# Layer norm, masked cross-attention, and prototype-routed low-rank expert layer

A Trainium2 kernel in raw Bass, and a series of changes to it. Each change is traced through the code, then its result is given.

The first part, `weave`, runs 256 attention units, 32 for each of eight batches, while the tensor engine also projects the keys, values and queries of the following batch in 16 tiles that alternate between two PSUM accumulators. Every engine walks the same unit numbers `w` in its own instruction stream, and semaphores such as `acc_ready` (one increment for each finished tile) and `rsum_wide_ready` (one for each `widen`) order the streams against each other. Scores go through bias, exponential with the row extreme, transposes and a weighted sum; outside the first four key tiles, each operand of the projections is split into a high and a low part and multiplied in three passes. In the last two batches GpSimd reuses the projection weight buffers `w_hi` and `w_lo` for twelve new weight chunks at the units in `CHUNKS_AT`, and splits the stored attention rows for the output projection. A second part, `finish`, applies the routed experts.

## The inputs

The reference program's inputs, by name, type and shape:

~~~text
x: float32 [8, 224, 512]
ctx_1024: float32 [8, 750, 512]
fside_1xSxS2_0: float32 [1, 224, 750]
mask_BxS2_bk0: bool [8, 750]
L0_xattn_in_proj_w: float32 [1536, 512]
L0_xattn_in_proj_b: float32 [1536]
L0_xattn_out_proj_w: float32 [512, 512]
L0_xattn_out_proj_b: float32 [512]
L0_ffn_prototypes: float32 [32, 512]
L0_ffn_B: float32 [32, 16, 512]
L0_ffn_A: float32 [32, 512, 16]
L0_ffn_bias: float32 [32, 512]
L0_ffn_temp: float32 []
~~~

## The kernel

This version passes the check below. Parts that the changes do not touch are left out, as marked.

~~~python
import itertools
import numpy as np
from contextlib import ExitStack
import concourse.bass as bass
from concourse import mybir
F32 = mybir.dt.float32
F32R = mybir.dt.float32r
U8 = mybir.dt.uint8
ALU = mybir.AluOpType
ACT = mybir.ActivationFunctionType
AX = mybir.AxisListType
P = 128
B, T, E = 8, 224, 512
S = 750
H, D = 16, 32
NP, RK = 32, 16
KT = E // P
HG = P // D
NG = H // HG
TC = 2
TW = T // TC
ST = 6
SW = S // ST
SH = (376, 374)
SO = (0, 376)
UG = HG * TC
UB = H * TC
SCALE = float(D) ** -0.5
EPS = 1e-5
FMAX = float(np.finfo(np.float32).max)
def apart(eng, passed):
    eng.sem_inc(passed, 1)
def layer_norm_stats(nc, eng, x, stats, mv, veps, sem, n, passed):
# ... lines 34 to 36 left out
    eng.wait_ge(sem, n + 2)
    apart(eng, passed)
    for c in range(TC):
        nc.vector.bn_aggr(mv[:, c, :], stats[:, c, :]).then_inc(sem, 1)
    eng.wait_ge(sem, n + 4)
    return nc.vector.tensor_scalar(veps[:, :], mv[:, :, 1], EPS, None, ALU.add)
def rsqrt_refined(nc, eng, sd, veps, r, t, sem, n):
    nc.vector.reciprocal(r[:, :], sd[:, :]).then_inc(sem, 1)
    eng.wait_ge(sem, n + 1)
    nc.vector.tensor_tensor(t[:, 0, :], r[:, :], r[:, :], ALU.mult).then_inc(sem, 1)
    eng.wait_ge(sem, n + 2)
    nc.vector.tensor_tensor(t[:, 1, :], t[:, 0, :], veps[:, :], ALU.mult).then_inc(sem, 1)
    eng.wait_ge(sem, n + 3)
    nc.vector.tensor_scalar(t[:, 2, :], t[:, 1, :], -0.5, 1.5, ALU.mult, ALU.add).then_inc(sem, 1)
    eng.wait_ge(sem, n + 4)
    nc.vector.tensor_tensor(t[:, 3, :], t[:, 2, :], r[:, :], ALU.mult).then_inc(sem, 1)
    eng.wait_ge(sem, n + 5)
def cut(tensor, at, shape):
    flat = tensor[:, :, :].rearrange("p a b -> p (a b)")
    return flat[0:shape[0], at:at + shape[1] * shape[2]].rearrange("p (a b) -> p a b", a=shape[1])
HC = 376
HALF_AT = (0, S - HC)
K_AT = (0, 2)
UNITS = B * UB
BT = ST // 2
NSC = 3
NPB = 3
CHUNKS_AT = (28, 29, 30, 31, UB + 1, UB + 2, UB + 3, UB + 9, UB + 10, UB + 13, UB + 17, UB + 18)
EARLY = 3
OUT_AT = (8, 15, 22)
OUT_UNITS = tuple(tuple(u for u in range(first, first + 7) if u % UG != 1)[0:6] for first in OUT_AT)
SPLITS_AT = {5: 0, 11: 1, 19: 2, 26: 3}
BIASES_AT = {7: 0, 15: 1, 22: 2, 29: 3}
ATTENDED_AT = {2: 0, 9: 1, 17: 2, 24: 3}
MASKED = 2.0 ** 127
BIAS_MAX = 2.0 ** 126
KEYS, VALUES, QUERIES = "keys", "values", "queries"
KEY_TILES = [(KEYS, i) for i in range(2 * NG)]
VALUE_TILES = [(VALUES, s) for s in range(ST)]
QUERY_TILES = [(QUERIES, j) for j in range(NG // 2)]
FIRST_TILES = KEY_TILES + QUERY_TILES + VALUE_TILES
NEXT_TILES = [tile for half in range(2) for pair in itertools.zip_longest(
    KEY_TILES[half * NG:(half + 1) * NG], VALUE_TILES[half * BT:(half + 1) * BT]) for tile in pair if tile]
NEXT_TILES.insert(NG, QUERY_TILES[0])
NEXT_TILES.insert(2 * NG, QUERY_TILES[1])
LATE_TILES = VALUE_TILES[BT:]
LAST_TILES = (KEY_TILES[0:1] + VALUE_TILES[0:1] + KEY_TILES[1:2] + VALUE_TILES[1:2] + QUERY_TILES[0:1] + KEY_TILES[2:5]
              + VALUE_TILES[2:3] + KEY_TILES[5:6] + QUERY_TILES[1:2] + KEY_TILES[6:8] + LATE_TILES)
LATE = 8
NT = len(FIRST_TILES)
HALF_A_TILES = (2 * NG + NG // 2 + 3, 2 * NG)
STEPS = {KEYS: 3 * KT, VALUES: 3 * KT, QUERIES: 6 * KT}
WEIGHT = {KEYS: 171, VALUES: 231, QUERIES: 110}
X_AT = (4, 5)
def tiles_of(b):
    return FIRST_TILES if b == 0 else NEXT_TILES if b < B - 1 else LAST_TILES
def steps_of(b, n):
    return KT if b == 0 and n < NG else STEPS[tiles_of(b)[n][0]]
def tile_ends(b):
    return list(itertools.accumulate(steps_of(b, n) for n in range(NT)))
def tile_count(pos):
    b, n = divmod(pos, NT)
    kind = tiles_of(b)[n][0]
    a_batch = [k for k, i in FIRST_TILES].count(kind)
    return kind, b * a_batch + [k for k, i in tiles_of(b)[0:n + 1]].count(kind)
def step_shares(cost, units):
    share = sum(cost) / len([u for u in range(units) if u % UG != 1])
    cuts, at, given, spent = [], 0, 0.0, 0.0
    for u in range(units):
        given += share if u % UG != 1 else 0.0
        start = at
        while at < len(cost) and spent + cost[at] / 2 <= given:
            spent += cost[at]
            at += 1
        if u == units - 1:
            at = len(cost)
        n = at - start
        cuts.append((start, start + n * 2 // 5, start + n * 13 // 20, at))
    return cuts
def batch_cuts(b):
    cost = [WEIGHT[kind] for kind, i in tiles_of(b) for m in range(STEPS[kind])]
    if b < B - 1:
        return step_shares(cost, UB)
    first = tile_ends(b)[NT - 1 - len(LATE_TILES)]
    late = [tuple(first + n for n in cuts) for cuts in step_shares(cost[first:], LATE)]
    return step_shares(cost[0:first], UB) + late
CUTS = [None] + [batch_cuts(b) for b in range(1, B)]
def pieces_of(w):
    for b in range(1, B):
        u = w - UB * (b - 1)
        if 0 <= u < UB or UB <= u < len(CUTS[b]):
            return b, CUTS[b][u]
    return B - 1, (0,) * 4
def key_staging(b, i):
    return (i % NG, i // NG) if b == 0 else (i % 2, 2 + NG * (b - 1) + i // 2)
def query_staging(b, j):
    return (1 - j, 0) if b == 0 else (0, 2 * b - 1 + j)
def ended(w, *pieces):
    b, cuts = pieces_of(w)
    ends = tile_ends(b)
    return [(b, n) for n in range(NT) for p in pieces if cuts[p] < ends[n] <= cuts[p + 1]]
class Shared:
    def __init__(self, nc, ctx):
        def sb(name, shape, dt=F32):
            return ctx.enter_context(nc.sbuf_tensor(name, shape, dt))
        self.ident = sb("ident", [P, P])
        self.w_hi = [sb(f"w_hi{j}", [P, KT, E], F32R) for j in range(3)]
        self.w_lo = [sb(f"w_lo{j}", [P, KT, E], F32R) for j in range(3)]
        self.ctx_raw = sb("ctx_raw", [P, KT, HC])
        self.kq_parts = sb("kq_parts", [P, 1, 4 * HC + 4 * T])
        self.at_in = cut(self.kq_parts, 0, [P, NG, T])
        self.x_res = cut(self.kq_parts, NG * T, [TW, TC, E])
        self.y2 = cut(self.ctx_raw, 0, [TW, TC, E])
        self.v_first = sb("v_first", [P, ST, E])
        self.x1_first = cut(self.v_first, 0, [TW, EARLY * TC, E])
        self.at_hi = sb("at_hi", [P, KT, T], F32R)
        self.at_lo = sb("at_lo", [P, KT, T], F32R)
        self.bo_row = sb("bo_row", [TW, E])
        self.xb = sb("xb", [TW, TC, E])
        self.at_loaded = ctx.enter_context(nc.semaphore("at_loaded"))
        self.xr_loaded = ctx.enter_context(nc.semaphore("xr_loaded"))
        self.bo_loaded = ctx.enter_context(nc.semaphore("bo_loaded"))
        self.at_hi_ready = ctx.enter_context(nc.semaphore("at_hi_ready"))
        self.at_ready = ctx.enter_context(nc.semaphore("at_ready"))
        self.xb_ready = ctx.enter_context(nc.semaphore("xb_ready"))
        self.o_ready = ctx.enter_context(nc.semaphore("o_ready"))
        self.x1_ready = ctx.enter_context(nc.semaphore("x1_ready"))
        self.y2_ready = ctx.enter_context(nc.semaphore("y2_ready"))
        self.attn_stored = [ctx.enter_context(nc.semaphore(f"attn_stored{p}")) for p in range(2)]
def load_attended(eng, sh, x, attn_t, b, at_loaded, xr_loaded):
    eng.dma_start(sh.at_in, attn_t[b].rearrange("(g p) t -> p g t", p=P)).then_inc(at_loaded, 16)
    eng.dma_start(sh.x_res, x[b].rearrange("(c t) e -> t c e", c=TC)).then_inc(xr_loaded, 16)
def split_attended(eng, sh, part, at_loaded, loads, b, passed):
    hi, lo = part
    eng.wait_ge(at_loaded, 16 * loads)
    apart(eng, passed)
    eng.tensor_scalar(hi[:, :, :], sh.at_in, 1.0, 0.0, ALU.mult, ALU.add).then_inc(sh.at_hi_ready, 1)
    eng.wait_ge(sh.at_hi_ready, b + 1)
    eng.tensor_tensor(lo[:, :, :], sh.at_in, hi[:, :, :].bitcast(F32), ALU.subtract).then_inc(sh.at_ready, 1)
# ... lines 176 to 180 left out
def weave(nc, x, ctx_t, bias, mask, w_in_t, b_in, bv, b_out, scratch, attn_t, w_dram, sh):
    with ExitStack() as ctx:
        def sb(name, shape, dt=F32):
            return ctx.enter_context(nc.sbuf_tensor(name, shape, dt))
        def sem(name):
            return ctx.enter_context(nc.semaphore(name))
        def ps(name, shape):
            return ctx.enter_context(nc.psum_tensor(name, shape, F32))
# ... lines 189 to 191 left out
        NBLK = 3
        MROW = NBLK * D
# ... lines 194 to 223 left out
        nwt = sb("nwt", [TW, 4, TC])
        neg_max = sb("neg_max", [TW, UB])
        sums = sb("sums", [TW, UB])
        rsum = sb("rsum", [TW, UG])
        rsum_wide = sb("rsum_wide", [TW, TC, HG, D])
        rsum_t = sb("rsum_t", [P, T])
# ... lines 230 to 267 left out
        xt_ready = sem("xt_ready")
        acc_ready = sem("acc_ready")
        k_hi_ready = sem("k_hi_ready")
        k_ready = sem("k_ready")
# ... lines 272 to 295 left out
        def _(eng):
            for started in attn_stored:
                eng.sem_inc(started, 1)
            def load_half(b, f):
                eng.dma_start(ctx_raw[:, :, :],
                              ctx_t[b, :, HALF_AT[f]:HALF_AT[f] + HC].rearrange("(k p) s -> p k s", p=P))\
                   .then_inc(ctx_loaded[f], 16)
            def load_x(b):
                eng.dma_start(x_in[:, :, :], x[b].rearrange("(c t) e -> t c e", c=TC)).then_inc(x_loaded, 16)
            def store_tile(b, n):
                kind, i = tiles_of(b)[n]
                if kind == KEYS:
                    f, g = divmod(i, NG)
                    r, n = key_staging(b, i)
                    eng.wait_ge(k_ready, 2 * NG * b + i + 1)
                    for part, src in enumerate((k_hi, k_lo)):
                        eng.dma_start(scratch["k"][b, part, g * P:(g + 1) * P, SO[f]:SO[f] + SH[f]],
                                      src[r][:, 0:SH[f]].bitcast(F32)).then_inc(k_stored[r], 16)
                if kind == QUERIES:
                    r, n = query_staging(b, i)
                    eng.wait_ge(q_ready, 2 * b + i + 1)
# ... lines 317 to 320 left out
            def load_keys(n):
                b, g = divmod(n, NG)
                p = g % 2
                if n >= 2:
                    eng.wait_ge(score_ready, UG * (n - 1))
                r, before = key_staging(b, NG + g)
                eng.wait_ge(k_stored[r], 32 * (before + 1))
# ... lines 328 to 340 left out
            def store_attn(n):
                b, g = divmod(n, NG)
                eng.wait_ge(attn_ready, n + 1)
                eng.dma_start(attn_t[b, g * P:(g + 1) * P, :], attn[n % 2][:, :]).then_inc(attn_stored[n % 2], 16)
# ... lines 345 to 365 left out
            eng.wait_ge(ctx_ready[0], KT)
            eng.wait_ge(acc_ready, NG)
            load_half(1, 0)
            eng.wait_ge(xt_ps_ready, TC)
# ... lines 370 to 380 left out
            for w in range(UNITS + 4):
                b, u = divmod(w, UB)
                for tile in ended(w - 1, 0, 1, 2):
                    store_tile(*tile)
                if u % UG == 6 and w // UG + 2 < B * NG:
                    load_keys(w // UG + 2)
                if u % UG == 3 and w > UG:
                    store_attn(w // UG - 1)
                if b < B - 2:
                    if u == 10:
# ... lines 391 to 398 left out
                if b == B - 1 and u in ATTENDED_AT:
                    n = ATTENDED_AT[u]
                    if n == 0:
                        for r in range(2):
                            eng.wait_ge(k_stored[r], 32 * (2 + NG * (B - 1)))
                        eng.wait_ge(q_stored[0], 32 * (1 + 2 * (B - 1)))
                    else:
                        eng.wait_ge(sh.at_ready, n)
                        eng.wait_ge(sh.xb_ready, n)
# ... lines 408 to 411 left out
        def _(eng):
# ... lines 413 to 416 left out
            def split(b, f, k):
                src = ctx_raw[:, k, :]
                eng.wait_ge(ctx_loaded[f], 16 * b)
                if k == 0:
                    eng.wait_ge(acc_ready, NT * (b - 1) + (HALF_A_TILES[b > 1] if f == 0 else NT))
                eng.tensor_scalar(ctx_hi[f][:, k, :], src, 1.0, 0.0, ALU.mult, ALU.add).then_inc(ctx_hi_done[f], 1)
                eng.wait_ge(ctx_hi_done[f], KT * b + k + 1)
# ... lines 424 to 437 left out
            def split_weights(i):
                j, k = divmod(i, KT)
                eng.wait_ge(wf_loaded[i % 2], 16 * (i // 2 + 1))
                eng.tensor_scalar(w_hi[j][:, k, :], wf_stage[i % 2], 1.0, 0.0, ALU.mult, ALU.add)\
                   .then_inc(wf_hi_done, 1)
                eng.wait_ge(wf_hi_done, i + 1)
                eng.tensor_tensor(w_lo[j][:, k, :], wf_stage[i % 2], w_hi[j][:, k, :].bitcast(F32), ALU.subtract)\
                   .then_inc(wf_lo_done, 1)
            def root(b):
                eng.wait_ge(veps_ready, b + 1)
                eng.tensor_tensor(rstd[:, :], veps[:, :], halves[:, :], ALU.pow).then_inc(root_ready, 1)
            eng.wait_ge(halves_ready, 1)
            root(0)
            eng.wait_ge(mask_loaded, 16)
            eng.tensor_scalar(mask_f[:, 0, :], mask_u8[:, :], MASKED, 0.0, ALU.mult, ALU.add).then_inc(mask_ready, 1)
            root(1)
            for k in range(KT):
                split(1, 0, k)
            for w in range(UNITS):
                b, u = divmod(w, UB)
                if u % UG == 0 and w:
                    widen(w // UG - 1)
                if b < B - 1 and u in (2, 4, 6, 8):
                    split(b + 1, 1, u // 2 - 1)
                if b < B - 2 and u in (20, 22, 24, 26):
                    split(b + 2, 0, u // 2 - 10)
                if b < B - 2 and u == 23:
                    root(b + 2)
                if b == B - 2 and u == 12:
                    eng.wait_ge(ctx_ready[1], KT * B)
                    for i in range(2):
                        load_weights(i)
                since = w - UB * (B - 2)
                if since in CHUNKS_AT:
                    i = CHUNKS_AT.index(since)
                    if i == 0:
                        eng.wait_ge(acc_ready, NT * (B - 1) + LAST_TILES.index(QUERY_TILES[1]) + 1)
                    if i == KT:
                        eng.wait_ge(acc_ready, NT * B - len(LATE_TILES))
                    if i == 2 * KT:
                        eng.wait_ge(acc_ready, NT * B)
                    split_weights(i)
                    if i + 2 < len(w_dram) * KT:
                        load_weights(i + 2)
                if b == B - 1 and u in SPLITS_AT:
                    n = SPLITS_AT[u]
                    if n < 2:
                        eng.wait_ge(acc_ready, NT * B - len(LATE_TILES))
                    else:
                        eng.wait_ge(sh.o_ready, TC * (n - 1))
                    split_attended(eng, sh, at_part[n % 2], sh.at_loaded, n + 1, n, passed)
                if b == B - 1 and u in BIASES_AT:
                    n = BIASES_AT[u]
                    if n == 0:
                        eng.wait_ge(sh.bo_loaded, 16)
                        eng.wait_ge(xt_ps_ready, TC * B)
                    else:
                        eng.wait_ge(sh.x1_ready, TC * n)
                    add_output_bias(eng, sh, sh.xr_loaded, n + 1)
            root(B)
            widen(B * NG - 1)
        @block.scalar
        def _(eng):
            def high_tile(b, n):
                kind, i = tiles_of(b)[n]
                src = acc[n % 2]
                if kind == KEYS:
                    f, g = divmod(i, NG)
                    r, before = key_staging(b, i)
                    if before:
                        eng.wait_ge(k_stored[r], 32 * before)
                    eng.wait_ge(acc_ready, NT * b + n + 1)
                    nc.scalar.activation(k_hi[r][:, 0:SH[f]], src[:, 0:SH[f]], ACT.Identity,
                                         bias=bias_col[:, NG + g:NG + g + 1]).then_inc(k_hi_ready, 1)
                if kind == QUERIES:
                    r, before = query_staging(b, i)
                    if before:
                        eng.wait_ge(q_stored[r], 32 * before)
                    eng.wait_ge(acc_ready, NT * b + n + 1)
                    for m in range(2):
                        g = 2 * i + m
                        nc.scalar.activation(q_hi[r][:, m, :], src[:, m * T:(m + 1) * T], ACT.Identity,
                                             bias=nbq[:, g:g + 1]).then_inc(q_hi_ready, 1)
            def high_x(b, c, src):
                if b and c == 0:
                    eng.wait_ge(acc_ready, NT * (b - 1) + NT)
                eng.wait_ge(xt_ps_ready, TC * b + c + 1)
                nc.scalar.activation(xt_hi[:, :, c * TW:(c + 1) * TW],
                                     src[:, 0:KT * TW].rearrange("p (k t) -> p k t", k=KT),
                                     ACT.Copy).then_inc(xt_hi_ready, 1)
            def exp(w):
                eng.wait_ge(added, w + 1)
                nc.scalar.activation(scores[:, w % NSC, :], scores[:, w % NSC, :], ACT.Exp,
                                     bias=neg_max[:, w % UB:w % UB + 1], scale=-1.0,
                                     accum_out=sums[:, w % UB:w % UB + 1]).then_inc(exp_done, 1)
            def copy(w):
                q, h = divmod(w, HG)
                if h == 0 and q >= NPB:
                    eng.wait_ge(weigh_done, (q - NPB) // TC + 1)
                eng.wait_ge(prob_ready[1], w + 1)
                nc.scalar.activation(probs_sb[q % NPB][0:SW, h * ST + BT:(h + 1) * ST, :],
                                     prob_ps[1][0:SW, 0:BT * TW].rearrange("p (s t) -> p s t", s=BT),
                                     ACT.Copy).then_inc(prob_copied[1], 1)
            def sums_out(n):
                eng.wait_ge(out_ready, n + 1)
                nc.scalar.activation(rsum_t[:, :], out_ps[:, 256:256 + T], ACT.Copy).then_inc(rsum_t_ready, 1)
            def high_queries(k):
                eng.wait_ge(wq_loaded[k], 16)
                nc.scalar.activation(w_hi[0][:, k, :], w_stage[0][:, k, :], ACT.Copy, scale=-SCALE)\
                    .then_inc(wq_hi_ready, 1)
            def high_values(k):
                eng.wait_ge(wv_loaded[k], 16)
                nc.scalar.activation(w_hi[2][:, k, :], w_stage[2][:, k, :], ACT.Copy).then_inc(wv_hi_ready, 1)
# ... lines 551 to 555 left out
            eng.wait_ge(bias_col_loaded, 16)
            for n in range(NT):
                if n == 2 * NG - 1:
                    for c in range(TC):
# ... lines 560 to 582 left out
            for w in range(UNITS + 3):
                b, u = divmod(w, UB)
                if w + 1 < UNITS:
                    exp(w + 1)
                for tile in ended(w - 1, 2) + ended(w, 0):
                    high_tile(*tile)
                if b + 1 < B and u in X_AT:
                    high_x(b + 1, X_AT.index(u), out_ps)
                if w < UNITS:
                    copy(w)
                for tile in ended(w, 1):
                    high_tile(*tile)
                if u % UG == 2 and w > UG:
                    sums_out(w // UG - 1)
        @block.vector
        def _(eng):
            def low_tile(b, n):
                kind, i = tiles_of(b)[n]
                src = acc[n % 2]
                if kind == KEYS:
                    f, g = divmod(i, NG)
                    r, before = key_staging(b, i)
                    eng.wait_ge(k_hi_ready, 2 * NG * b + i + 1)
                    nc.vector.scalar_tensor_tensor(
                        k_lo[r][:, 0:SH[f]], src[:, 0:SH[f]], bias_col[:, NG + g:NG + g + 1],
                        k_hi[r][:, 0:SH[f]].bitcast(F32), ALU.add, ALU.subtract).then_inc(k_ready, 1)
                elif kind == VALUES:
                    if b >= 2:
                        eng.wait_ge(weigh_done, NG * (b - 1))
                    if b == 1:
                        for r in (2, 3):
                            eng.wait_ge(k_stored[r], 64)
                        eng.wait_ge(q_stored[1], 32)
                    eng.wait_ge(acc_ready, NT * b + n + 1)
                    nc.vector.tensor_tensor(v_sb[b % 2][0:SW, i, :], src[0:SW, :], bv_row[:, :], ALU.add)\
                        .then_inc(v_ready, 1)
                else:
                    r, before = query_staging(b, i)
                    eng.wait_ge(q_hi_ready, NG * b + 2 * i + 2)
# ... lines 622 to 633 left out
            def x_stats(b, c):
                eng.wait_ge(x_loaded, 16 * (b + 1))
                nc.vector.bn_stats(stats[:, c, :], x_in[:, c, :]).then_inc(stat_step, 1)
            def x_variance(b):
# ... lines 638 to 640 left out
                eng.wait_ge(stat_step, 2 * TC * (b + 1))
                nc.vector.tensor_scalar(veps[:, :], mv[:, :, 1], EPS, None, ALU.add).then_inc(veps_ready, 1)
            def residual(b, c):
                if c == 0:
# ... lines 645 to 649 left out
            def row_stats(c):
                eng.wait_ge(sh.x1_ready, c + 1)
                nc.vector.bn_stats(stats[:, c, :], sh.x1_first[:, c, :]).then_inc(stat_step, 1)
            def normalise_rows():
                eng.wait_ge(newton_step, 4 * B + 4)
                eng.wait_ge(wf_lo_done, len(w_dram) * KT)
                for c in range(TC):
                    last = nc.vector.tensor_scalar(sh.y2[:, c, :], sh.x1_first[:, c, :], mv[:, c, 0:1],
# ... lines 658 to 669 left out
            def normalise(b, c):
                eng.wait_ge(newton_step, 4 * b + 4)
                nc.vector.tensor_scalar(x_in[:, c, :], x_in[:, c, :], mv[:, c, 0:1], nwt[:, 3, c:c + 1],
                                        ALU.subtract, ALU.mult).then_inc(xn_ready, 1)
# ... lines 674 to 678 left out
            def low_values(k):
                eng.wait_ge(wv_hi_ready, k + 1)
                nc.vector.tensor_tensor(w_lo[2][:, k, :], w_stage[2][:, k, :], w_hi[2][:, k, :].bitcast(F32),
                                        ALU.subtract).then_inc(wv_ready, 1)
            def negate_bias(c):
                eng.wait_ge(bias_loaded, 16)
                nc.vector.tensor_scalar(neg_bias[:, c, :], neg_bias[:, c, :], -1.0, BIAS_MAX, ALU.mult, ALU.min)\
                    .then_inc(bias_ready, 1)
            def add(w):
# ... lines 688 to 691 left out
                nc.vector.tensor_tensor_reduce(
                    out=scores[:, w % NSC, :], in0=score_ps[:, at:at + S], in1=neg_bias[:, w // HG % TC, :],
                    scale=1.0, scalar=FMAX, op0=ALU.add, op1=ALU.min,
                    accum_out=neg_max[:, w % UB:w % UB + 1]).then_inc(added, 1)
            def copy(w):
                q, h = divmod(w, HG)
# ... lines 698 to 703 left out
            def invert(n):
                eng.wait_ge(exp_done, UG * (n + 1))
                if n:
                    eng.wait_ge(rsum_wide_ready, n)
                g = n % NG
                nc.vector.reciprocal(rsum[:, :], sums[:, g * UG:(g + 1) * UG]).then_inc(rsum_ready, 1)
            def output(n):
                eng.wait_ge(rsum_t_ready, n + 1)
# ... lines 712 to 724 left out
            eng.wait_ge(bias_col_loaded, 16)
            nc.vector.tensor_scalar(nbq[:, :], bias_col[:, 0:NG], -SCALE, None, ALU.mult).then_inc(nbq_ready, 1)
            eng.wait_ge(nbq_ready, 1)
            for n in range(NT):
# ... lines 729 to 731 left out
                if n == 2 * NG + 2:
                    eng.wait_ge(bv_loaded, 16)
                if n == NT - 1:
                    eng.wait_ge(bias_ready, TC)
                    eng.wait_ge(wq_ready, KT)
# ... lines 737 to 770 left out
            for w in range(UNITS + 3):
                b, u = divmod(w, UB)
                if w < UNITS:
                    copy(w)
                if u % UG == 0 and w:
                    invert(w // UG - 1)
                for tile in ended(w - 1, 1, 2):
                    low_tile(*tile)
# ... lines 779 to 782 left out
                if b + 1 < B and u in X_AT:
                    low_x(b + 1, X_AT.index(u), out_ps)
                if u % UG == 2 and w > UG:
                    output(w // UG - 1)
                for n, units in enumerate(OUT_UNITS):
                    for c in range(TC):
                        if w == UNITS - UB + units[3 * c + 2] + 1:
                            residual(n, c)
                if w in (UNITS - 2, UNITS - 1):
# ... lines 792 to 807 left out
        def _(eng):
# ... lines 809 to 811 left out
            PASSES = ((0, 0), (0, 1), (1, 0))
            def project_steps(b, m0, m1):
                first = 0
                for n, (kind, i) in enumerate(tiles_of(b)):
                    pos, end = NT * b + n, first + steps_of(b, n)
                    for m in range(max(m0, first), min(m1, end)):
                        r = m - first
                        k, (a, c) = r // 3 % KT, PASSES[r % 3]
                        if r == 0 and pos >= 2:
                            before, count = tile_count(pos - 2)
                            eng.wait_ge(evacuated[before], count)
                        if pos < NG:
                            if pos == 0:
                                eng.wait_ge(wk_loaded[r], 16)
                                eng.wait_ge(ctx0_loaded[0][r], 16)
                            last = nc.tensor.matmul(acc[n % 2][:, 0:SH[0]], w_stage[1][:, r, i * P:(i + 1) * P],
                                                    ctx_raw[:, r, 0:SH[0]], start=(r == 0), stop=(r == KT - 1))
                        elif kind == KEYS:
                            f, g = divmod(i, NG)
                            if pos == NG and r == 0:
                                eng.wait_ge(wk_ready, KT)
                            if r == 0 and g == 0:
                                eng.wait_ge(ctx_ready[f], KT * (b + 1))
                            last = nc.tensor.matmul(acc[n % 2][:, 0:SH[f]], w_part[a][1][:, k, g * P:(g + 1) * P],
                                                    ctx_part[c][f][:, k, K_AT[f]:K_AT[f] + SH[f]],
                                                    start=(r == 0), stop=(m == end - 1))
                        elif kind == VALUES:
                            f = i // 3
                            at = i * SW - HALF_AT[f]
                            if pos == FIRST_TILES.index((VALUES, 0)) and r % 3 == 0:
                                eng.wait_ge(ctx_ready[0], KT)
                                eng.wait_ge(wv_ready, k + 1)
                            last = nc.tensor.matmul(acc[n % 2][0:SW, :], ctx_part[c][f][:, k, at:at + SW],
                                                    w_part[a][2][:, k, :], start=(r == 0), stop=(m == end - 1))
                        else:
                            half = r // (3 * KT)
                            g = 2 * i + half
                            if r == 0 and i == 0:
                                eng.wait_ge(wq_ready, KT)
                                eng.wait_ge(xt_ready, TC * (b + 1))
                            last = nc.tensor.matmul(acc[n % 2][:, half * T:(half + 1) * T],
                                                    w_part[a][0][:, k, g * P:(g + 1) * P], x_part[c][:, k, :],
                                                    start=(r % (3 * KT) == 0), stop=(r % (3 * KT) == 3 * KT - 1))
                        if m == end - 1:
                            last.then_inc(acc_ready, 1)
                    first = end
            def project_out(n, m0, m1):
                for m in range(m0, m1):
                    c, r = divmod(m, 3 * NG)
                    k, (a, d) = r // 3, PASSES[r % 3]
                    if m == 0:
                        eng.wait_ge(sh.at_ready, n + 1)
                    if r == 0:
                        if n == 0:
                            kind, count = tile_count(NT * B - TC + c)
                            eng.wait_ge(evacuated[kind], count)
                        else:
                            eng.wait_ge(sh.x1_ready, TC * (n - 1) + c + 1)
                    last = nc.tensor.matmul(acc[c][0:TW, :], at_part[n % 2][a][:, k, c * TW:(c + 1) * TW],
                                            w_part[d][0][:, k, :], start=(r == 0), stop=(r == 3 * NG - 1))
                    if r == 3 * NG - 1:
                        last.then_inc(sh.o_ready, 1)
            def turn_x(b, c, dst):
                eng.wait_ge(xn_ready, TC * b + c + 1)
                for k in range(KT):
                    last = nc.tensor.transpose(dst[:, k * TW:(k + 1) * TW], x_in[:, c, k * P:(k + 1) * P],
                                               ident[0:TW, 0:TW])
                last.then_inc(xt_ps_ready, 1)
            def score(w):
                n, h, c = w // UG, w % HG, w // HG % TC
                b, g = divmod(n, NG)
                p = n % 2
                if w % UG == 0:
                    eng.wait_ge(kq_loaded[p], 208 * b + 16 + 96 * (g // 2 + 1))
                at = 786 * (w % 2)
                main = (0, 512) if w % 2 == 0 else (S - 512, S)
                mid = (512, S) if w % 2 == 0 else (0, S - 512)
                if w >= 2:
                    eng.wait_ge(added, w - 1)
                nc.tensor.matmul(score_ps[:, at + main[0]:at + main[1]], q_st[p][:, h, c * TW:(c + 1) * TW],
                                 k_st[p][:, h, main[0]:main[1]], start=True, stop=True)
                if w >= 1:
                    eng.wait_ge(added, w)
                nc.tensor.matmul(score_ps[:, at + mid[0]:at + mid[1]], q_st[p][:, h, c * TW:(c + 1) * TW],
                                 k_st[p][:, h, mid[0]:mid[1]], start=True, stop=True).then_inc(score_ready, 1)
            def turn(w, j):
                if j == 0:
                    eng.wait_ge(exp_done, w + 1)
                if w:
                    eng.wait_ge(prob_copied[j], w)
                for s in range(BT):
                    last = nc.tensor.transpose(prob_ps[j][0:SW, s * TW:(s + 1) * TW],
                                               scores[:, w % NSC, (BT * j + s) * SW:(BT * j + s + 1) * SW],
                                               ident[0:TW, 0:TW])
                last.then_inc(prob_ready[j], 1)
            def weigh(n):
# ... lines 908 to 912 left out
                for j in range(2):
                    eng.wait_ge(prob_copied[j], UG * (n + 1))
                for c, s, h in itertools.product(range(TC), range(ST), range(HG)):
                    last = nc.tensor.matmul(out_ps[h * D:(h + 1) * D, c * TW:(c + 1) * TW],
                                            v_sb[b % 2][0:SW, s, (g * HG + h) * D:(g * HG + h + 1) * D],
                                            probs_sb[(TC * n + c) % NPB][0:SW, h * ST + s, :],
                                            start=(s == 0), stop=(s == ST - 1))
                last.then_inc(weigh_done, 1)
            def turn_sums(n):
                eng.wait_ge(rsum_wide_ready, n + 1)
                for c in range(TC):
                    last = nc.tensor.transpose(out_ps[:, 256 + c * TW:256 + (c + 1) * TW],
                                               rsum_wide[:, c, :, :].rearrange("t r d -> t (r d)"),
                                               ident[0:TW, 0:TW])
                last.then_inc(out_ready, 1)
            eng.wait_ge(ident_ready, 1)
            before_x = tile_ends(0)[2 * NG - 2]
            project_steps(0, 0, before_x)
            for c in range(TC):
                turn_x(0, c, prob_ps[c])
            last_value = tile_ends(0)[NT - 2]
            project_steps(0, before_x, last_value)
            eng.wait_ge(ones_ready, 2)
            score(0)
            project_steps(0, last_value, last_value + 2 * KT)
            score(1)
            project_steps(0, last_value + 2 * KT, last_value + 3 * KT)
            for w in range(UNITS + 2):
                b, u = divmod(w, UB)
                ahead, m = pieces_of(w)
                if w < UNITS:
                    turn(w, 0)
                if b + 1 < B and u in X_AT:
                    if u == X_AT[0]:
                        if b:
                            eng.wait_ge(attn_ready, NG * b)
                    else:
                        eng.wait_ge(xt_ready, TC * (b + 1) + 1)
                    turn_x(b + 1, X_AT.index(u), out_ps)
                project_steps(ahead, m[0], m[1])
                if w + 2 < UNITS:
                    score(w + 2)
                project_steps(ahead, m[1], m[2])
                out = [(n, 4 * units.index(u)) for n, units in enumerate(OUT_UNITS) if b == B - 1 and u in units]
                for n, step in out:
                    project_out(n, step, step + 2)
                if w < UNITS:
                    turn(w, 1)
                project_steps(ahead, m[2], m[3])
                for n, step in out:
                    project_out(n, step + 2, step + 4)
                if u % UG == 1 and w > UG:
                    weigh(w // UG - 1)
                    turn_sums(w // UG - 1)
def finish(nc, x, attn_t, protos, protos_t, f_bias, temp, out, sh):
    with ExitStack() as ctx:
        def sb(name, shape, dt=F32):
            return ctx.enter_context(nc.sbuf_tensor(name, shape, dt))
        def sem(name):
            return ctx.enter_context(nc.semaphore(name))
        def ps(name, shape):
            return ctx.enter_context(nc.psum_tensor(name, shape, F32))
        PM = P // RK
        MT = NP // PM
        pt_stage = sb("pt_stage", [P, KT, NP])
        pt_hi = sb("pt_hi", [P, KT, NP], F32R)
        pt_lo = sb("pt_lo", [P, KT, NP], F32R)
        protos_sb = sb("protos_sb", [NP, E])
        squares = sb("squares", [TW, E])
        proto_squares = sb("proto_squares", [NP, E])
        p2 = sb("p2", [NP, 1])
        bst_raw = sb("bst_raw", [P, E])
        bst_hi = sb("bst_hi", [P, E], F32R)
        bst = sb("bst", [P, E], F32R)
        temp_col = sb("temp_col", [TW, 1])
        t_neg = sb("t_neg", [TW, 1])
# ... lines 989 to 1075 left out
        TOPS = 10
        LAST = B - 1
# ... lines 1078 to 1082 left out
            def store(b):
                for c in range(TC):
                    eng.wait_ge(y_ready, 1 + TC * b + c + 1)
                    eng.dma_start(out[b, c * TW:(c + 1) * TW, :], y_out[c][:, :]).then_inc(y_stored[c], 16)
# ... lines 1087 to 1098 left out
            def load(b):
                eng.wait_ge(at_ready, b)
                eng.wait_ge(xb_ready, b)
                load_attended(eng, sh, x, attn_t, b, at_more_loaded, xr_more_loaded)
# ... lines 1103 to 1117 left out
            def deviation(b):
                eng.wait_ge(veps_ready, b)
                nc.scalar.activation(sd[:, :], veps[:, :], ACT.Sqrt).then_inc(sd_ready, 1)
# ... lines 1121 to 1136 left out
            def distance_root(b):
                eng.wait_ge(d2_ready, b + 1)
                nc.scalar.activation(dist[:, :, :], d2[:, :, :], ACT.Sqrt).then_inc(dist_ready, 1)
            def second_weight(b):
                eng.wait_ge(gap_ready, b + 1)
                nc.scalar.activation(ez[:, :], gap[:, :], ACT.Exp, scale=inv_t[:, 0:1]).then_inc(ez_ready, 1)
# ... lines 1143 to 1147 left out
            def route_turned(b):
                eng.wait_ge(route_ps_ready, 1 + b + 1)
                nc.scalar.activation(route_t[:, :], route_ps[:, 0:T], ACT.Copy).then_inc(route_t_ready, 1)
            def experts(b):
                eng.wait_ge(gated_ready, b + 1)
                nc.scalar.activation(g_hi[:, :, :], gated[:, :, :], ACT.Copy).then_inc(g_hi_ready, 1)
# ... lines 1154 to 1195 left out
        def _(eng):
            for started in (y_ready,):
                eng.sem_inc(started, 1)
            def small_first():
                eng.wait_ge(small_step, 1)
                nc.vector.tensor_tensor(pt_lo[:, :, :], pt_stage[:, :, :], pt_hi[:, :, :].bitcast(F32), ALU.subtract)\
                    .then_inc(pt_ready, 1)
# ... lines 1203 to 1224 left out
            def x1_of(b):
                return sh.x1_first[:, TC * b:TC * (b + 1), :] if b < EARLY else x1[:, b - EARLY, :, :]
            def norm(b):
                eng.wait_ge(x1_ready, TC * (b + 1))
                layer_norm_stats(nc, eng, x1_of(b), stats, mv, veps, ln_step, 9 * (b - 1), passed)\
                    .then_inc(veps_ready, 1)
# ... lines 1231 to 1245 left out
            def routing_dot(b):
                eng.wait_ge(dot_ps_ready, b + 1)
                nc.vector.tensor_scalar(dot[:, :], dot_ps[0:NP, 0:T], -2.0, p2[:, 0:1], ALU.mult, ALU.add)\
                    .then_inc(dot_ready, 1)
            def routing(b):
# ... lines 1251 to 1257 left out
                eng.wait_ge(dist_ready, b + 1)
                nc.vector.tensor_scalar(near[:, :, :], dist[:, :, :], -1.0, None, ALU.mult).then_inc(top_step, 1)
                eng.wait_ge(top_step, n + 1)
                apart(eng, passed)
# ... lines 1262 to 1269 left out
            def routing_weights(b):
                n = TOPS * b
                eng.wait_ge(ez_ready, b + 1)
                nc.vector.tensor_scalar(ez1[:, :], ez[:, :], 1.0, None, ALU.add).then_inc(top_step, 1)
                eng.wait_ge(top_step, n + 7)
                nc.vector.reciprocal(wt[:, 0, :], ez1[:, :]).then_inc(top_step, 1)
# ... lines 1276 to 1305 left out
            def gated_low(b):
                eng.wait_ge(g_hi_ready, 1 + b + 1)
                nc.vector.tensor_tensor(g_lo[:, :, :], gated[:, :, :], g_hi[:, :, :].bitcast(F32), ALU.subtract)\
                    .then_inc(g_ready, 1)
# ... lines 1310 to 1367 left out
        def _(eng):
            for started in (route_ps_ready,):
                eng.sem_inc(started, 1)
            def three_passes(out_ap, left, right, tiles, first=True, last=True):
                n = 0
                for k in range(tiles):
# ... lines 1374 to 1378 left out
            def w_of(j):
                return lambda a, k: (w_hi, w_lo)[a][j][:, k, :]
            def project_out(b, c):
                if c == 0:
                    eng.wait_ge(at_ready, b + 1)
                if b > EARLY:
                    eng.wait_ge(x1_ready, TC * (b - 1) + c + 1)
                if b > EARLY + 1:
                    eng.wait_ge(gated_ready, b - EARLY - 1)
                three_passes(big[c][0:TW, :], lambda a, k: (at_hi, at_lo)[a][:, k, c * TW:(c + 1) * TW], w_of(0), NG)\
                    .then_inc(o_ready, 1)
# ... lines 1390 to 1492 left out
def build(nc, x, ctx_t, bias, mask, w_in_t, b_in, bv, w_out_t, b_out, protos, protos_t, fb_t, fa_t, f_bias, temp,
          out):
    scratch = {
        "q": nc.dram_tensor("q_parts", [B, 2, E, T], F32, kind="Internal").ap(),
        "k": nc.dram_tensor("k_parts", [B, 2, E, S], F32, kind="Internal").ap(),
        "v": nc.dram_tensor("v_all", [B, NG, SW, ST, P], F32, kind="Internal").ap(),
        "mask": nc.dram_tensor("mask_rows", [B, S], F32, kind="Internal").ap(),
    }
    attn_t = nc.dram_tensor("attn_t", [B, E, T], F32, kind="Internal").ap()
# ... lines 1502 to 1505 left out
def kernel(**inputs):
# ... lines 1507 to 1529 left out
    for name, a in laid.items():
        a = np.ascontiguousarray(a)
        arrays[f"in_{name}"] = a
        args.append(nc.dram_tensor(f"in_{name}", a.shape, mybir.dt.from_np(a.dtype), kind="ExternalInput").ap())
    out = nc.dram_tensor("out", (B, T, E), F32, kind="ExternalOutput").ap()
# ... lines 1535 to 1538 left out
~~~

## The check

Each version is built for the chip and then run in the instruction-level simulator with its race detector on. The run must end, and the outputs must be finite and agree with the reference within bounds. A version can fail by a data race (a PSUM bank conflict among them), a semaphore race, a deadlock, NaN or inf, wrong values, a read of memory that it has not written, or a refusal by the build. The simulator fills memory that was never written with NaN and refuses most reads of bytes that still belong to an earlier tile.

## Change 1, to the kernel above

This one passes the check and is taken as given; a later change starts from it.

~~~diff
--- before.py
+++ after.py
@@ -61,7 +61,7 @@
 BT = ST // 2
 NSC = 3
 NPB = 3
-CHUNKS_AT = (28, 29, 30, 31, UB + 1, UB + 2, UB + 3, UB + 9, UB + 10, UB + 13, UB + 17, UB + 18)
+CHUNKS_AT = (20, 23, 26, 29, UB + 1, UB + 2, UB + 3, UB + 9, UB + 10, UB + 13, UB + 17, UB + 18)
 EARLY = 3
 OUT_AT = (8, 15, 22)
 OUT_UNITS = tuple(tuple(u for u in range(first, first + 7) if u % UG != 1)[0:6] for first in OUT_AT)
@@ -89,7 +89,7 @@
 WEIGHT = {KEYS: 171, VALUES: 231, QUERIES: 110}
 X_AT = (4, 5)
 def tiles_of(b):
-    return FIRST_TILES if b == 0 else NEXT_TILES if b < B - 1 else LAST_TILES
+    return FIRST_TILES if b == 0 else NEXT_TILES
 def steps_of(b, n):
     return KT if b == 0 and n < NG else STEPS[tiles_of(b)[n][0]]
 def tile_ends(b):
@@ -99,41 +99,32 @@
     kind = tiles_of(b)[n][0]
     a_batch = [k for k, i in FIRST_TILES].count(kind)
     return kind, b * a_batch + [k for k, i in tiles_of(b)[0:n + 1]].count(kind)
-def step_shares(cost, units):
-    share = sum(cost) / len([u for u in range(units) if u % UG != 1])
+def step_shares(b):
+    cost = [WEIGHT[kind] for kind, i in tiles_of(b) for m in range(STEPS[kind])]
+    last = UB
+    share = sum(cost) / len([u for u in range(last) if u % UG != 1])
     cuts, at, given, spent = [], 0, 0.0, 0.0
-    for u in range(units):
+    for u in range(last):
         given += share if u % UG != 1 else 0.0
         start = at
         while at < len(cost) and spent + cost[at] / 2 <= given:
             spent += cost[at]
             at += 1
-        if u == units - 1:
+        if u == last - 1:
             at = len(cost)
         n = at - start
         cuts.append((start, start + n * 2 // 5, start + n * 13 // 20, at))
-    return cuts
-def batch_cuts(b):
-    cost = [WEIGHT[kind] for kind, i in tiles_of(b) for m in range(STEPS[kind])]
-    if b < B - 1:
-        return step_shares(cost, UB)
-    first = tile_ends(b)[NT - 1 - len(LATE_TILES)]
-    late = [tuple(first + n for n in cuts) for cuts in step_shares(cost[first:], LATE)]
-    return step_shares(cost[0:first], UB) + late
-CUTS = [None] + [batch_cuts(b) for b in range(1, B)]
-def pieces_of(w):
-    for b in range(1, B):
-        u = w - UB * (b - 1)
-        if 0 <= u < UB or UB <= u < len(CUTS[b]):
-            return b, CUTS[b][u]
-    return B - 1, (0,) * 4
+    return cuts + [(len(cost),) * 4] * (UB - last)
+CUTS = [None] + [step_shares(b) for b in range(1, B)]
 def key_staging(b, i):
     return (i % NG, i // NG) if b == 0 else (i % 2, 2 + NG * (b - 1) + i // 2)
 def query_staging(b, j):
     return (1 - j, 0) if b == 0 else (0, 2 * b - 1 + j)
 def ended(w, *pieces):
-    b, cuts = pieces_of(w)
-    ends = tile_ends(b)
+    b, u = w // UB + 1, w % UB
+    if w < 0 or b >= B:
+        return []
+    cuts, ends = CUTS[b][u], tile_ends(b)
     return [(b, n) for n in range(NT) for p in pieces if cuts[p] < ends[n] <= cuts[p + 1]]
 class Shared:
     def __init__(self, nc, ctx):
@@ -471,10 +462,8 @@
                 if since in CHUNKS_AT:
                     i = CHUNKS_AT.index(since)
                     if i == 0:
-                        eng.wait_ge(acc_ready, NT * (B - 1) + LAST_TILES.index(QUERY_TILES[1]) + 1)
+                        eng.wait_ge(acc_ready, NT * (B - 1) + NEXT_TILES.index(QUERY_TILES[1]) + 1)
                     if i == KT:
-                        eng.wait_ge(acc_ready, NT * B - len(LATE_TILES))
-                    if i == 2 * KT:
                         eng.wait_ge(acc_ready, NT * B)
                     split_weights(i)
                     if i + 2 < len(w_dram) * KT:
@@ -482,7 +471,7 @@
                 if b == B - 1 and u in SPLITS_AT:
                     n = SPLITS_AT[u]
                     if n < 2:
-                        eng.wait_ge(acc_ready, NT * B - len(LATE_TILES))
+                        eng.wait_ge(acc_ready, NT * B)
                     else:
                         eng.wait_ge(sh.o_ready, TC * (n - 1))
                     split_attended(eng, sh, at_part[n % 2], sh.at_loaded, n + 1, n, passed)
@@ -939,7 +928,7 @@
             project_steps(0, last_value + 2 * KT, last_value + 3 * KT)
             for w in range(UNITS + 2):
                 b, u = divmod(w, UB)
-                ahead, m = pieces_of(w)
+                m = CUTS[b + 1][u] if b + 1 < B else (0,) * 4
                 if w < UNITS:
                     turn(w, 0)
                 if b + 1 < B and u in X_AT:
@@ -949,16 +938,16 @@
                     else:
                         eng.wait_ge(xt_ready, TC * (b + 1) + 1)
                     turn_x(b + 1, X_AT.index(u), out_ps)
-                project_steps(ahead, m[0], m[1])
+                project_steps(b + 1, m[0], m[1])
                 if w + 2 < UNITS:
                     score(w + 2)
-                project_steps(ahead, m[1], m[2])
+                project_steps(b + 1, m[1], m[2])
                 out = [(n, 4 * units.index(u)) for n, units in enumerate(OUT_UNITS) if b == B - 1 and u in units]
                 for n, step in out:
                     project_out(n, step, step + 2)
                 if w < UNITS:
                     turn(w, 1)
-                project_steps(ahead, m[2], m[3])
+                project_steps(b + 1, m[2], m[3])
                 for n, step in out:
                     project_out(n, step + 2, step + 4)
                 if u % UG == 1 and w > UG:
~~~

## Change 2, on top of change 1

This one passes the check and is taken as given; a later change starts from it.

~~~diff
--- before.py
+++ after.py
@@ -79,10 +79,6 @@
     KEY_TILES[half * NG:(half + 1) * NG], VALUE_TILES[half * BT:(half + 1) * BT]) for tile in pair if tile]
 NEXT_TILES.insert(NG, QUERY_TILES[0])
 NEXT_TILES.insert(2 * NG, QUERY_TILES[1])
-LATE_TILES = VALUE_TILES[BT:]
-LAST_TILES = (KEY_TILES[0:1] + VALUE_TILES[0:1] + KEY_TILES[1:2] + VALUE_TILES[1:2] + QUERY_TILES[0:1] + KEY_TILES[2:5]
-              + VALUE_TILES[2:3] + KEY_TILES[5:6] + QUERY_TILES[1:2] + KEY_TILES[6:8] + LATE_TILES)
-LATE = 8
 NT = len(FIRST_TILES)
 HALF_A_TILES = (2 * NG + NG // 2 + 3, 2 * NG)
 STEPS = {KEYS: 3 * KT, VALUES: 3 * KT, QUERIES: 6 * KT}
~~~

## Change 3, to the kernel above

~~~diff
--- before.py
+++ after.py
@@ -61,7 +61,7 @@
 BT = ST // 2
 NSC = 3
 NPB = 3
-CHUNKS_AT = (28, 29, 30, 31, UB + 1, UB + 2, UB + 3, UB + 9, UB + 10, UB + 13, UB + 17, UB + 18)
+CHUNKS_AT = (20, 23, 26, 29, UB + 1, UB + 2, UB + 3, UB + 9, UB + 10, UB + 13, UB + 17, UB + 18)
 EARLY = 3
 OUT_AT = (8, 15, 22)
 OUT_UNITS = tuple(tuple(u for u in range(first, first + 7) if u % UG != 1)[0:6] for first in OUT_AT)
~~~

The first four entries of `CHUNKS_AT` move from units 28 to 31 to units 20, 23, 26 and 29, and the tile order and waits stay. Two things are to be checked: whether `QUERY_TILES[1]` in `LAST_TILES` can raise `acc_ready` without a `widen` that follows the first chunk's wait, and whether `load_weights` refills `wf_stage` only after its last reader.

`LAST_TILES` has `QUERY_TILES[1]` at index 10, so the first chunk waits for 112 + 11 = 123 on `acc_ready`. The steps ahead of the late tiles cost 30012, which is about 1071.9 for each of 28 sharing units. The cost through `KEY_TILES[5]`, index 9, is 23268: 22 shares, unit 24, w = 216, count 122. The cost through `QUERY_TILES[1]` is 25908: 25 shares, unit 28, w = 220.

The chunk now stands at w = 212 in the GpSimd stream, and `widen(26)` comes behind it at w = 216. The tensor engine reaches `turn_sums(26)` at w = 217 and needs `rsum_wide_ready` at 27, while `widen(0)` to `widen(25)` have given 26. It stops there with `acc_ready` at 122. GpSimd waits for the tile of w = 220, the tensor engine waits for the `widen` of w = 216, and neither stream can pass its wait.

For `wf_stage`, the first two loads stay at `u == 12` and each `load_weights(i + 2)` still follows `split_weights(i)`. The move alters no order there; the circle stops the kernel.

Verdict: it deadlocks.

Result: the version deadlocked.

~~~text
DeadlockException: Deadlock detected!
simulate(): machine quiescent with 17 timeline(s) still parked — deadlock:
  Core 0: PE waits for PL, PL waits for PE.
  Core 0: PE is stuck at I-11123 (Matmult, kernel.py:924): rsum_wide_ready (Sem187) is 26 and must be >= 27. PL I-1116 (TensorCopy, kernel.py:430) would add 1, but comes 8 instructions after I-1102, where PL is stuck; 5 more instructions would add to it.
  Core 0: PL is stuck at I-1102 (EventSemaphore, just before kernel.py:441): acc_ready (Sem164) is 122 and must be 
~~~

## Change 4, to the kernel above

~~~diff
--- before.py
+++ after.py
@@ -482,7 +482,7 @@
                 if b == B - 1 and u in SPLITS_AT:
                     n = SPLITS_AT[u]
                     if n < 2:
-                        eng.wait_ge(acc_ready, NT * B - len(LATE_TILES))
+                        eng.wait_ge(acc_ready, NT * B)
                     else:
                         eng.wait_ge(sh.o_ready, TC * (n - 1))
                     split_attended(eng, sh, at_part[n % 2], sh.at_loaded, n + 1, n, passed)
~~~

Before the first two `split_attended` calls, the wait on `acc_ready` is raised from all but the late value tiles to all tiles of the last batch. Two things are to be checked: whether the tensor engine reaches `NT * B` without work queued behind this wait, such as `widen`, and whether `project_out`, waiting on `sh.at_ready`, comes after the late `project_steps` in program order.

The three late value tiles cost 3·2772 = 8316 and are shared over `LATE` = 8 units, of which seven carry 1188 each. The last step falls in unit 7, so `acc_ready` reaches `NT * B` = 128 at w = 231. GpSimd waits for it at w = 229, with `widen(27)` of w = 224 ahead and `widen(28)` of w = 232 behind. The tensor engine needs `widen(27)` for `turn_sums(27)` at w = 225 and `widen(28)` only at w = 233. The value evacuation in `low_tile` waits for `weigh_done` at 24, given by `weigh(23)` at w = 193, and for `acc_ready`. The count is reached without anything behind the wait. The second split, at w = 235, follows chunk 8 at w = 234, which already waits for 128.

`OUT_UNITS[0]` is (8, 10, 11, 12, 13, 14), so the first `project_out`, with its wait for `sh.at_ready` at 1, stands at w = 232. `pieces_of` hands out the late steps at w = 224 to 231. Every late matmul therefore precedes that wait in the tensor stream, and the higher count only delays the split.

Verdict: it passes the check.

Result: the version passed the check.

## Change 5, on top of change 2

~~~diff
--- before.py
+++ after.py
@@ -61,7 +61,7 @@
 BT = ST // 2
 NSC = 3
 NPB = 3
-CHUNKS_AT = (20, 23, 26, 29, UB + 1, UB + 2, UB + 3, UB + 9, UB + 10, UB + 13, UB + 17, UB + 18)
+CHUNKS_AT = (28, 29, 30, 31, UB + 1, UB + 2, UB + 3, UB + 9, UB + 10, UB + 13, UB + 17, UB + 18)
 EARLY = 3
 OUT_AT = (8, 15, 22)
 OUT_UNITS = tuple(tuple(u for u in range(first, first + 7) if u % UG != 1)[0:6] for first in OUT_AT)
~~~

The first four entries of `CHUNKS_AT` move from units 20, 23, 26 and 29 to units 28 to 31, while every batch after the first keeps `NEXT_TILES`. Two things are to be checked: whether the `acc_ready` waits still cover the last reads of `w_hi` and `w_lo` before `split_weights` overwrites them, and whether no engine needs a later `widen` to satisfy those waits.

Chunk `i` writes part `j = i // KT`, so chunks 0 to 3, now at w = 220 to 223, overwrite the query weights. Chunk 0 still waits for 112 + 8 + 1 = 121, and `QUERY_TILES[1]`, index 8 of `NEXT_TILES`, is their last projection reader. Chunk 4, at w = 225, waits for `NT * B` = 128 before the key weights change; `KEY_TILES[7]` is index 15 and `VALUE_TILES[5]` index 14, so 128 covers parts 1 and 2. The Trainium skill ("TensorE: Matmul & The Clock Gate") has matmuls complete in program order, so a tile's count covers all tiles before it.

The count 121 is reached in unit 18, w = 210: cost 21804 against about 1368.9 a share takes 16 shares. By then the tensor engine has needed no `widen` later than `widen(25)`, from w = 208. All 128 tiles end by unit 31, w = 223, needing `widen(26)` for `turn_sums(26)` at w = 217; GpSimd issues it at w = 216, ahead of chunk 0. `widen(27)` at w = 224 follows chunk 3 and precedes chunk 4, and its consumer `turn_sums(27)` stands at w = 225. Neither of these two `acc_ready` waits depends on a `widen` behind it.

Verdict: it passes the check.

Result: the version passed the check.
